# A change to a kernel

A Trainium2 kernel in raw Bass. Each change is traced through the code before it is run; then its result is given, and at the end why.

## The reference

~~~python
import numpy as np
import jax
import jax.numpy as jnp
def _softmax(x, axis=-1):
    return jax.nn.softmax(x, axis=axis)
def _gelu(x):
    return jax.nn.gelu(x, approximate=True)
def _silu(x):
    return jax.nn.silu(x)
def _sigmoid(x):
    return jax.nn.sigmoid(x)
def _layernorm(x, axis=-1, eps=1e-05):
    m = jnp.mean(x, axis=axis, keepdims=True)
    v = jnp.var(x, axis=axis, keepdims=True)
    return (x - m) / jnp.sqrt(v + eps)
def _scatter_add(tgt, idx, src, axis=0):
    return tgt.at[idx].add(src)
def _segment_sum(src, seg, n):
    return jax.ops.segment_sum(src, seg, n)
kernel_name = 'mk_rec_standalone_d1_rec_r8_596371'
def setup_inputs(seed: int=0):
    np.random.seed(seed)
    _w = jnp.asarray
    def _rec_inputs():
        import jax
        import jax.numpy as jnp
        _rk = jax.random.key(seed)
        r_state = -0.000928989 + 1.00043 * jax.random.normal(jax.random.fold_in(_rk, 1), (2048, 256), jnp.float32)
        r_token = jax.random.randint(jax.random.fold_in(_rk, 2), (2048,), 49, 31986, jnp.int32)
        return (r_state, r_token)
    r_state, r_token = _rec_inputs()
    def _L0_rec_setup():
        import jax, jax.numpy as jnp
        import numpy as np
        VOCAB = 4000
        HIDDEN = 256
        NLAYERS = 6
        BATCH = 512
        key = jax.random.key(seed)
        k1, k2, k3, k4 = jax.random.split(key, 4)
        state = jax.random.normal(k1, (BATCH, HIDDEN), dtype=jnp.float32)
        token = jax.random.randint(k2, (BATCH,), 0, VOCAB, dtype=jnp.int32)
        ih = jax.random.normal(k3, (NLAYERS, VOCAB, HIDDEN), dtype=jnp.float32) * 0.02
        hh = jax.random.normal(k4, (NLAYERS, HIDDEN, HIDDEN), dtype=jnp.float32) * 0.02
        return {'state': state, 'token': token, 'ih': ih, 'hh': hh}
    _L0_rec_all = _L0_rec_setup()
    _L0_rec_in = {k: v for k, v in _L0_rec_all.items() if k in ('ih', 'hh')}
    del _L0_rec_all
    return {'r_state': r_state, 'r_token': r_token, 'L0_rec_ih': _L0_rec_in['ih'], 'L0_rec_hh': _L0_rec_in['hh']}
def reference(r_state, r_token, L0_rec_ih, L0_rec_hh):
    import jax
    import jax.numpy as jnp
    def _L0_rec_ref(state, token, ih, hh):
        import jax, jax.numpy as jnp
        import numpy as np
        VOCAB = 4000
        HIDDEN = 256
        NLAYERS = 6
        BATCH = 512
        n_layers = ih.shape[0]
        for i in range(n_layers):
            gate = ih[i][token]
            state = jnp.tanh(state + jnp.matmul(state, hh[i]) * gate)
        return state
    y = _L0_rec_ref(r_state, r_token, L0_rec_ih, L0_rec_hh)
    return y
_drawn_inputs = setup_inputs
def setup_inputs(seed=0):
    import zlib
    import numpy as np
    out = dict(_drawn_inputs(seed))
    spreads = {}
    factors = {'L0_rec_ih': 3.854, 'L0_rec_hh': 3.835}
    for name, (base, spread) in spreads.items():
        noise = np.random.default_rng([zlib.crc32(name.encode()), seed]).standard_normal(out[name].shape)
        drawn = base * np.exp(spread * noise) if base else spread * noise
        out[name] = jnp.asarray(drawn.astype(out[name].dtype))
    for name, factor in factors.items():
        out[name] = (out[name] * factor).astype(out[name].dtype)
    return out
~~~

## The kernel

This version passes the check below.

~~~python
import concourse.bass as bass
from concourse import mybir
from contextlib import ExitStack
def gated_recurrence(nc, token, state_cols, state_rows, weights, gate_rows, out):
    fp32, fp16 = mybir.dt.float32, mybir.dt.float16
    i32, u32 = mybir.dt.int32, mybir.dt.uint32
    ALU = mybir.AluOpType
    ACT = mybir.ActivationFunctionType
    P = 128
    ROWS = token.shape[0]
    LAYERS, _, KC, HID = weights.shape
    VOCAB = gate_rows.shape[0] - (P - 1)
    TILES = ROWS // P
    PAIR = 2
    PAIRS = TILES // PAIR
    LAST = LAYERS - 1
    SPLIT = LAYERS - 1
    order = [(l, q) for l in range(LAYERS) for q in range(PAIRS)]
    at = {lq: i for i, lq in enumerate(order)}
    STEPS = len(order)
    END = STEPS - 1
    DMA_PAIRS = (1, 3, 5, 7)
    LAST_TURN = (LAST - 1, PAIRS - 1)
    TURN_LAG = 3
    HEAD_LAG, HEAD_ROWS_LAG = 3, 1
    REST_LAG, REST_ROWS_LAG = 4, 2
    LAST_ON_DVE = (3, 5, 7)
    WHOLE = 3
    ACT_FILLS = {-1: (4, 7, 10), 1: (12,), 3: (14,)}
    DVE_FILLS = {-1: (3, 5, 6, 8, 9), 0: (11,), 2: (13,), 3: (15,)}
    GROUPS = ((0, 1), (1, SPLIT))
    SUMS_AT = {0: 0, 2: 1, 3: 2, 4: 3, 5: 4}
    TOTALS_AT = {3: 0, 9: 1}
    HEADS_AT = {3: 0, 12: 1, 20: 2, 28: 3, 36: 4}
    RESTS_AT = {4: 0, 13: 1, 21: 2, 29: 3, 37: 4}
    WARM = 9
    TOP = 14
    STATE_SCALE = float(2 ** 15)
    MANTISSA, BIAS = 23, 127
    INDEX_STEPS, SCALE_STEPS = 3, 4
    LOAD_LAG = 3
    PRODUCTS, TURNED, COPIES = 3, 2, 2
    def by_dma(i):
        return order[i][0] < LAST and order[i][1] in DMA_PAIRS and order[i] != LAST_TURN
    def by_pe(i):
        return order[i][0] < LAST and not by_dma(i)
    def on_pool(i):
        layer, q = order[i]
        return layer > 0 and not (layer == LAST and q in LAST_ON_DVE)
    def pe_turns(i):
        return sum(by_pe(n) for n in range(i + 1))
    def dma_turns(i):
        return sum(by_dma(n) for n in range(i + 1))
    def pool_adds(i):
        return sum(on_pool(n) for n in range(i + 1))
    def vector_adds(i):
        return i + 1 - pool_adds(i)
    def landed(l, q):
        return 16 * (l + 1)
    def cuts(i):
        return [slice(j, j + 1) for j in range(PAIR)] if i == END else [slice(0, PAIR)]
    with ExitStack() as ctx:
        def sb(name, shape, dt):
            return ctx.enter_context(nc.sbuf_tensor(name, shape, dt))
        def ps(name, shape, dt):
            return ctx.enter_context(nc.psum_tensor(name, shape, dt))
        def sem(name):
            return ctx.enter_context(nc.semaphore(name))
        state = sb("state", [P, TILES, HID], fp32)
        first_cols = sb("first_cols", [P, PAIRS, KC, PAIR * P], fp32)
        split_cols = sb("split_cols", [P, PAIRS, 2, PAIR, KC, P], fp16)
        split_rows = sb("split_rows", [P, PAIRS, 2, PAIR, HID], fp16)
        gates = sb("gates", [P, TILES, LAYERS, HID], fp32)
        last_row = sb("last_row", [P, LAYERS * HID], fp32)
        sums = sb("sums", [P, PAIRS, PAIR, HID], fp32)
        w_full = sb("w_full", [P, LAYERS, KC * HID], fp32)
        w_head = sb("w_head", [P, SPLIT, KC * HID], fp16)
        w_rest = sb("w_rest", [P, SPLIT, KC * HID], fp16)
        w_abs = sb("w_abs", [P, KC * HID], fp32)
        w_sum = sb("w_sum", [P, SPLIT], fp32)
        w_total = sb("w_total", [P, SPLIT], fp32)
        w_expo = sb("w_expo", [P, SPLIT], i32)
        w_up = sb("w_up", [P, SPLIT], i32)
        w_down = sb("w_down", [P, SPLIT], i32)
        ones = sb("ones", [P, P], fp32)
        ident = sb("ident", [P, P], fp32)
        tok = sb("tok", [P, TILES], i32)
        wrap = sb("wrap", [P, TILES], fp32)
        tok_wrapped = sb("tok_wrapped", [P, TILES], fp32)
        index = sb("index", [P, TILES], u32)
        limit = sb("limit", [P, 1], i32)
        limit_f = sb("limit_f", [P, 1], fp32)
        products = [ps(f"products{n}", [P, PAIR, HID], fp32) for n in range(PRODUCTS)]
        turned = [ps(f"turned{n}", [P, PAIR, KC, P], fp32) for n in range(TURNED)]
        copies = [ps(f"copies{n}", [P, PAIR, HID], fp32) for n in range(COPIES)]
        spare = ps("spare", [P, PAIR, HID], fp32)
        tok_in = sem("tok_in")
        last_in = sem("last_in")
        w_in = [sem(f"w_in{l}") for l in range(LAYERS)]
        cols_in = [sem(f"cols_in{q}") for q in range(PAIRS)]
        rows_in = [sem(f"rows_in{q}") for q in range(PAIRS)]
        gates_in = [sem(f"gates_in{q}") for q in range(PAIRS)]
        act_filled = sem("act_filled")
        vector_filled = sem("vector_filled")
        ident_zero = sem("ident_zero")
        ident_ready = sem("ident_ready")
        limit_ready = sem("limit_ready")
        ones_ready = sem("ones_ready")
        index_steps = sem("index_steps")
        scale_steps = sem("scale_steps")
        w_sum_ready = sem("w_sum_ready")
        total_ready = sem("total_ready")
        w_head_ready = sem("w_head_ready")
        w_rest_ready = sem("w_rest_ready")
        product_ready = sem("product_ready")
        gated_ready = sem("gated_ready")
        vector_added = sem("vector_added")
        pool_added = sem("pool_added")
        state_ready = sem("state_ready")
        turned_ready = sem("turned_ready")
        turned_in = [sem(f"turned_in{q}") for q in range(PAIRS)]
        copy_ready = sem("copy_ready")
        head_ready = sem("head_ready")
        rest_ready = sem("rest_ready")
        head_rows_ready = sem("head_rows_ready")
        rest_rows_ready = sem("rest_rows_ready")
        stored = sem("stored")
        def pair_rows(t, q):
            return t[:, PAIR * q:PAIR * (q + 1), :]
        def product_bank(i, cut):
            return spare if cut.stop - cut.start < PAIR and cut.start > 0 else products[i % PRODUCTS]
        def turned_bank(i):
            return turned[(pe_turns(i) - 1) % TURNED]
        def copy_bank(i):
            return copies[(dma_turns(i) - 1) % COPIES]
        block = ctx.enter_context(nc.Block())
        @block.sync
        def _(sp):
            def load_cols(q):
                sp.dma_start(first_cols[:, q].rearrange("p c r -> p (c r)"),
                             state_cols[q].rearrange("k c r -> k (c r)")).then_inc(cols_in[q], 16)
            def load_rows(q):
                sp.dma_start(pair_rows(state, q), pair_rows(state_rows, q)).then_inc(rows_in[q], 16)
            def load_weights(l):
                sp.dma_start(w_full[:, l], weights[l].rearrange("p c n -> p (c n)")).then_inc(w_in[l], 16)
            sp.dma_start(tok[:, :], token.rearrange("(p t) -> p t", t=TILES)).then_inc(tok_in, 16)
            sp.dma_start(last_row[:, :], gate_rows[VOCAB - 1:]).then_inc(last_in, 16)
            load_cols(0)
            load_weights(0)
            load_cols(1)
            load_rows(0)
            for i in range(STEPS):
                if i + 2 < PAIRS:
                    sp.wait_ge(product_ready, i + 1)
                    load_cols(i + 2)
                    load_rows(i + 1)
                    if i == 0:
                        load_weights(1)
                    elif i <= 2:
                        load_weights(2 * i)
                        load_weights(2 * i + 1)
                elif i + 2 == PAIRS:
                    load_rows(i + 1)
                if i >= LOAD_LAG and by_dma(i - LOAD_LAG):
                    q = order[i - LOAD_LAG][1]
                    sp.wait_ge(rest_rows_ready, dma_turns(i - LOAD_LAG))
                    sp.dma_start_transpose(split_cols[:, q].rearrange("p s j k r -> p (s j k) r"),
                                           split_rows[:, q].rearrange("p s j n -> p (s j n)")).then_inc(turned_in[q], 16)
            out_v = out.rearrange("(p t) h -> p t h", t=TILES)
            stores = 0
            for i in range(STEPS):
                layer, q = order[i]
                if layer == LAST:
                    for n, cut in enumerate(cuts(i)):
                        stores += 1
                        sp.wait_ge(state_ready, i + 1 + n)
                        sp.dma_start(pair_rows(out_v, q)[:, cut], pair_rows(state, q)[:, cut]).then_inc(stored, 16)
            sp.wait_ge(stored, 16 * stores)
        @block.gpsimd
        def _(pool):
            nc.gpsimd.iota(limit[:, :], pattern=[[0, 1]], base=VOCAB - 1, channel_multiplier=1).then_inc(limit_ready, 1)
            nc.gpsimd.memset(ident[:, :], 0.0).then_inc(ident_zero, 1)
            pool.wait_ge(ident_zero, 1)
            nc.gpsimd.affine_select(out=ident[:, :], in_=ident[:, :], compare_op=ALU.not_equal, fill=1.0,
                                    base=0, pattern=[[-1, P]], channel_multiplier=1).then_inc(ident_ready, 1)
            pool.wait_ge(index_steps, INDEX_STEPS)
            by_act = [t for tiles in ACT_FILLS.values() for t in tiles]
            by_vector = [t for tiles in DVE_FILLS.values() for t in tiles]
            for t in range(TILES):
                offset = bass.IndirectOffsetOnAxis(ap=index[:, t:t + 1], axis=0)
                row = gates[:, t].rearrange("p l h -> p (l h)")
                if t < WHOLE:
                    pool.indirect_dma_start(row, None, gate_rows, offset).then_inc(gates_in[t // PAIR], 16)
                    continue
                if t in by_act:
                    pool.wait_ge(act_filled, by_act.index(t) + 1)
                else:
                    pool.wait_ge(vector_filled, by_vector.index(t) + 1)
                pool.indirect_dma_start(row, None, gate_rows, offset, bounds_check=VOCAB - 1,
                                        oob_is_err=False).then_inc(gates_in[t // PAIR], 16)
            for i in range(STEPS):
                if on_pool(i):
                    q = order[i][1]
                    pool.wait_ge(gated_ready, i + 1)
                    nc.gpsimd.tensor_tensor(sums[:, q], sums[:, q], pair_rows(state, q),
                                            ALU.add).then_inc(pool_added, 1)
        @block.tensor
        def _(pe):
            def first_product(q, j, bank):
                for k in range(KC):
                    last = nc.tensor.matmul(bank[:, j, :], first_cols[:, q, k, j * P:(j + 1) * P],
                                            w_full[:, 0, k * HID:(k + 1) * HID],
                                            start=(k == 0), stop=(k == KC - 1))
                return last
            def split_product(l, q, j, bank):
                terms = [(s, w, k) for k in range(KC) for s, w in ((0, w_head), (0, w_rest), (1, w_head))]
                for n, (s, w, k) in enumerate(terms):
                    last = nc.tensor.matmul(bank[:, j, :], split_cols[:, q, s, j, k, :],
                                            w[:, l - 1, k * HID:(k + 1) * HID],
                                            start=(n == 0), stop=(n == len(terms) - 1))
                return last
            def product(i):
                layer, q = order[i]
                if layer == 0:
                    pe.wait_ge(cols_in[q], 16)
                    if i == 0:
                        pe.wait_ge(w_in[0], 16)
                elif by_dma(at[layer - 1, q]):
                    pe.wait_ge(turned_in[q], landed(layer - 1, q))
                else:
                    pe.wait_ge(rest_ready, pe_turns(at[layer - 1, q]))
                if layer > 0 and q == 0:
                    pe.wait_ge(w_rest_ready, layer)
                if i >= PRODUCTS:
                    pe.wait_ge(gated_ready, i + 1 - PRODUCTS)
                for cut in cuts(i):
                    bank = product_bank(i, cut)
                    for j in range(cut.start, cut.stop):
                        last = first_product(q, j, bank) if layer == 0 else split_product(layer, q, j, bank)
                    last.then_inc(product_ready, 1)
            def turn(i):
                q = order[i][1]
                pe.wait_ge(state_ready, i + 1)
                if pe_turns(i) > TURNED:
                    pe.wait_ge(rest_ready, pe_turns(i) - TURNED)
                for j in range(PAIR):
                    for k in range(KC):
                        last = nc.tensor.transpose(turned_bank(i)[:, j, k, :],
                                                   state[:, PAIR * q + j, k * P:(k + 1) * P], ident[:, :])
                last.then_inc(turned_ready, 1)
            def totals(group):
                lo, hi = GROUPS[group]
                pe.wait_ge(w_sum_ready, hi)
                nc.tensor.matmul(spare[:, 0, lo:hi], ones[:, :], w_sum[:, lo:hi],
                                 start=True, stop=True).then_inc(total_ready, 1)
            pe.wait_ge(ones_ready, 1)
            for _ in range(WARM):
                nc.tensor.matmul(spare[:, 0, 0:P], ones[:, :], ones[:, :], start=True, stop=True)
            pe.wait_ge(ident_ready, 1)
            for i in range(STEPS):
                product(i)
                if i in TOTALS_AT:
                    totals(TOTALS_AT[i])
                if i >= TURN_LAG and by_pe(i - TURN_LAG):
                    turn(i - TURN_LAG)
        @block.scalar
        def _(act):
            def fill(t):
                act.wait_ge(last_in, 16)
                nc.scalar.activation(gates[:, t].rearrange("p l h -> p (l h)"), last_row[:, :],
                                     ACT.Copy).then_inc(act_filled, 1)
            def w_sums(l):
                act.wait_ge(w_in[1 + l], 16)
                if l >= 1:
                    act.wait_ge(w_sum_ready, l)
                nc.scalar.activation(w_abs[:, :], w_full[:, 1 + l, :], ACT.Abs,
                                     accum_out=w_sum[:, l:l + 1]).then_inc(w_sum_ready, 1)
            def w_make_head(l):
                act.wait_ge(scale_steps, (1 if l == 0 else 2) * SCALE_STEPS)
                nc.scalar.activation(w_head[:, l, :], w_full[:, 1 + l, :], ACT.Copy,
                                     scale=w_up[:, :].bitcast(fp32)[:, l:l + 1]).then_inc(w_head_ready, 1)
            def make_head(i):
                q = order[i][1]
                act.wait_ge(turned_ready, pe_turns(i))
                nc.scalar.activation(split_cols[:, q, 0], turned_bank(i)[:, :, :, :], ACT.Copy,
                                     scale=STATE_SCALE).then_inc(head_ready, 1)
            def make_head_rows(i):
                q = order[i][1]
                act.wait_ge(copy_ready, dma_turns(i))
                nc.scalar.activation(split_rows[:, q, 0], copy_bank(i)[:, :, :], ACT.Copy,
                                     scale=STATE_SCALE).then_inc(head_rows_ready, 1)
            def new_state(i):
                q = order[i][1]
                if on_pool(i):
                    act.wait_ge(pool_added, pool_adds(i))
                else:
                    act.wait_ge(vector_added, vector_adds(i))
                for n, cut in enumerate(cuts(i)):
                    if n >= 1:
                        act.wait_ge(vector_added, vector_adds(i) + n)
                    nc.scalar.activation(pair_rows(state, q)[:, cut], sums[:, q, cut], ACT.Tanh).then_inc(state_ready, 1)
                if by_dma(i):
                    if dma_turns(i) > COPIES:
                        act.wait_ge(rest_rows_ready, dma_turns(i) - COPIES)
                    nc.scalar.activation(copy_bank(i)[:, :, :], sums[:, q], ACT.Tanh).then_inc(copy_ready, 1)
            for t in ACT_FILLS[-1]:
                fill(t)
            for i in range(STEPS):
                if i >= HEAD_LAG and by_pe(i - HEAD_LAG):
                    make_head(i - HEAD_LAG)
                if i >= HEAD_ROWS_LAG and by_dma(i - HEAD_ROWS_LAG):
                    make_head_rows(i - HEAD_ROWS_LAG)
                new_state(i)
                for t in ACT_FILLS.get(i, ()):
                    fill(t)
                if i in SUMS_AT:
                    w_sums(SUMS_AT[i])
                if i in HEADS_AT:
                    w_make_head(HEADS_AT[i])
        @block.vector
        def _(dve):
            def fill(t):
                dve.wait_ge(last_in, 16)
                nc.vector.tensor_copy(gates[:, t].rearrange("p l h -> p (l h)"),
                                      last_row[:, :]).then_inc(vector_filled, 1)
            def scales(group):
                lo, hi = GROUPS[group]
                done = group * SCALE_STEPS
                dve.wait_ge(total_ready, group + 1)
                nc.vector.tensor_scalar(w_total[:, lo:hi], spare[:, 0, lo:hi], 2.0 ** -90, None,
                                        ALU.max).then_inc(scale_steps, 1)
                dve.wait_ge(scale_steps, done + 1)
                nc.vector.tensor_scalar(w_expo[:, lo:hi], w_total[:, lo:hi].bitcast(i32), 0x7F800000, None,
                                        ALU.bitwise_and).then_inc(scale_steps, 1)
                dve.wait_ge(scale_steps, done + 2)
                nc.vector.tensor_scalar(w_up[:, lo:hi], w_expo[:, lo:hi], -1.0,
                                        float((2 * BIAS + TOP) << MANTISSA),
                                        ALU.mult, ALU.add).then_inc(scale_steps, 1)
                nc.vector.tensor_scalar(w_down[:, lo:hi], w_expo[:, lo:hi], -float((TOP + 15) << MANTISSA), None,
                                        ALU.add).then_inc(scale_steps, 1)
            def w_make_rest(l):
                dve.wait_ge(w_head_ready, l + 1)
                nc.vector.scalar_tensor_tensor(out=w_rest[:, l, :], in0=w_full[:, 1 + l, :],
                                               scalar=w_up[:, :].bitcast(fp32)[:, l:l + 1], in1=w_head[:, l, :],
                                               op0=ALU.mult, op1=ALU.subtract).then_inc(w_rest_ready, 1)
            def gated(i, n, cut):
                layer, q = order[i]
                dve.wait_ge(product_ready, i + 1 + n)
                if layer == 0:
                    dve.wait_ge(gates_in[q], 16 * PAIR)
                product = product_bank(i, cut)[:, cut]
                g = pair_rows(gates, q)[:, cut, layer, :]
                if layer == 0:
                    nc.vector.tensor_tensor(sums[:, q, cut], product, g, ALU.mult).then_inc(gated_ready, 1)
                else:
                    down = w_down[:, :].bitcast(fp32)[:, layer - 1:layer]
                    nc.vector.scalar_tensor_tensor(out=sums[:, q, cut], in0=product, scalar=down, in1=g,
                                                   op0=ALU.mult, op1=ALU.mult).then_inc(gated_ready, 1)
            def add_state(i, n, cut):
                layer, q = order[i]
                dve.wait_ge(gated_ready, i + 1 + n)
                if layer == 0:
                    dve.wait_ge(rows_in[q], 16)
                nc.vector.tensor_tensor(sums[:, q, cut], sums[:, q, cut], pair_rows(state, q)[:, cut],
                                        ALU.add).then_inc(vector_added, 1)
            def make_rest(i):
                q = order[i][1]
                dve.wait_ge(head_ready, pe_turns(i))
                nc.vector.scalar_tensor_tensor(out=split_cols[:, q, 1], in0=turned_bank(i)[:, :, :, :],
                                               scalar=STATE_SCALE, in1=split_cols[:, q, 0], op0=ALU.mult,
                                               op1=ALU.subtract).then_inc(rest_ready, 1)
            def make_rest_rows(i):
                q = order[i][1]
                dve.wait_ge(head_rows_ready, dma_turns(i))
                nc.vector.scalar_tensor_tensor(out=split_rows[:, q, 1], in0=copy_bank(i)[:, :, :], scalar=STATE_SCALE,
                                               in1=split_rows[:, q, 0], op0=ALU.mult,
                                               op1=ALU.subtract).then_inc(rest_rows_ready, 1)
            nc.vector.memset(ones[:, :], 1.0).then_inc(ones_ready, 1)
            dve.wait_ge(limit_ready, 1)
            nc.vector.tensor_copy(limit_f[:, :], limit[:, :]).then_inc(limit_ready, 1)
            dve.wait_ge(tok_in, 16)
            nc.vector.tensor_scalar(wrap[:, :], tok[:, :], 0.0, float(VOCAB), ALU.is_lt,
                                    ALU.mult).then_inc(index_steps, 1)
            dve.wait_ge(index_steps, 1)
            nc.vector.tensor_tensor(tok_wrapped[:, :], tok[:, :], wrap[:, :], ALU.add).then_inc(index_steps, 1)
            dve.wait_ge(index_steps, 2)
            dve.wait_ge(limit_ready, 2)
            nc.vector.tensor_scalar(index[:, :], tok_wrapped[:, :], 0.0, limit_f[:, 0:1], ALU.max,
                                    ALU.min).then_inc(index_steps, 1)
            for t in DVE_FILLS[-1]:
                fill(t)
            for i in range(STEPS):
                for n, cut in enumerate(cuts(i)):
                    gated(i, n, cut)
                    if n == 0 and i >= REST_LAG and by_pe(i - REST_LAG):
                        make_rest(i - REST_LAG)
                    if n == 0 and i >= REST_ROWS_LAG and by_dma(i - REST_ROWS_LAG):
                        make_rest_rows(i - REST_ROWS_LAG)
                    if not on_pool(i):
                        add_state(i, n, cut)
                for t in DVE_FILLS.get(i, ()):
                    fill(t)
                if i in TOTALS_AT:
                    scales(TOTALS_AT[i])
                if i in RESTS_AT:
                    w_make_rest(RESTS_AT[i])
def kernel(**inputs):
    import numpy as _np
    import concourse.bacc as _bacc
    from concourse import mybir as _mybir
    from concourse.bass_utils import run_bass_kernel_spmd as _run
    state = _np.asarray(inputs["r_state"])
    token = _np.asarray(inputs["r_token"])
    ih = _np.asarray(inputs["L0_rec_ih"])
    hh = _np.asarray(inputs["L0_rec_hh"])
    rows, hid = state.shape
    layers, vocab, _ = ih.shape
    tiles, chunks = rows // 128, hid // 128
    gate_rows = ih.transpose(1, 0, 2).reshape(vocab, layers * hid)
    gate_rows = _np.concatenate([gate_rows, _np.repeat(gate_rows[-1:], 127, axis=0)])
    host = {
        "token": token,
        "state_cols": state.reshape(128, tiles // 2, 2, chunks, 128).transpose(1, 4, 3, 2, 0).reshape(
            tiles // 2, 128, chunks, 256),
        "state_rows": state.reshape(128, tiles, hid),
        "weights": hh.reshape(layers, chunks, 128, hid).transpose(0, 2, 1, 3),
        "gate_rows": gate_rows,
    }
    nc = _bacc.Bacc("TRN2", target_bir_lowering=False, num_devices=1)
    arrays, args = {}, []
    for name, a in host.items():
        a = _np.ascontiguousarray(a)
        arrays[f"in_{name}"] = a
        args.append(nc.dram_tensor(f"in_{name}", a.shape, _mybir.dt.from_np(a.dtype), kind="ExternalInput").ap())
    args.append(nc.dram_tensor("out_0", (rows, hid), _mybir.dt.float32, kind="ExternalOutput").ap())
    gated_recurrence(nc, *args)
    r = _run(nc, [arrays], core_ids=[0])
    return r.results[0]["out_0"]
~~~

## The check

Each version is built for the chip and then run in the instruction-level simulator with its race detector on. The run must end, and the outputs must be finite and agree with the reference within bounds. A version can fail by a data race, a semaphore race, a deadlock, NaN or inf, wrong values, a read of memory that it has not written, or a refusal by the build. The simulator fills memory that was never written with NaN and refuses most reads of bytes that still belong to an earlier tile. The race detector takes semaphore waits and drains, with what follows from them, as order. Queue order serves between TensorE's matmuls and transposes, except in the row-tile case below; on another engine it does not order a compute instruction's write after an earlier compute instruction's read, whatever the distance. It also counts as data races, when nothing orders them, two engines on one PSUM bank and 32-partition quadrant, reads included; two matmuls from different row tiles of one tiling mode into one bank and quadrant; and two Pool instructions in which different Q7 cores both read or both write the same 16 partitions, the cores being counted from each operand's start partition. A wait on an engine's compute instruction covers its earlier compute instructions. Most reads of SBUF or PSUM bytes last written under another tensor's name are refused, padding included.

## Change 1, to the kernel above

~~~diff
--- before.py
+++ after.py
@@ -1,7 +1,7 @@
 import concourse.bass as bass
 from concourse import mybir
 from contextlib import ExitStack
-def gated_recurrence(nc, token, state_cols, state_rows, weights, gate_rows, out):
+def gated_recurrence(nc, token, state_cols, weights, gate_rows, out):
     fp32, fp16 = mybir.dt.float32, mybir.dt.float16
     i32, u32 = mybir.dt.int32, mybir.dt.uint32
     ALU = mybir.AluOpType
@@ -22,22 +22,25 @@
     DMA_PAIRS = (1, 3, 5, 7)
     LAST_TURN = (LAST - 1, PAIRS - 1)
     TURN_LAG = 3
+    ROWS_LAG = 2
     HEAD_LAG, HEAD_ROWS_LAG = 3, 1
     REST_LAG, REST_ROWS_LAG = 4, 2
-    LAST_ON_DVE = (3, 5, 7)
+    LAST_ON_DVE = (3, 5, 6, 7)
     WHOLE = 3
-    ACT_FILLS = {-1: (4, 7, 10), 1: (12,), 3: (14,)}
-    DVE_FILLS = {-1: (3, 5, 6, 8, 9), 0: (11,), 2: (13,), 3: (15,)}
+    ACT_FILLS = {-1: (4, 6, 9, 11, 13), 0: (14,), 1: (15,)}
+    DVE_FILLS = {-1: (3, 5, 7, 8, 10, 12)}
     GROUPS = ((0, 1), (1, SPLIT))
-    SUMS_AT = {0: 0, 2: 1, 3: 2, 4: 3, 5: 4}
-    TOTALS_AT = {3: 0, 9: 1}
-    HEADS_AT = {3: 0, 12: 1, 20: 2, 28: 3, 36: 4}
-    RESTS_AT = {4: 0, 13: 1, 21: 2, 29: 3, 37: 4}
+    SUMS_AT = {1: 0, 3: 1, 4: 2, 5: 3, 6: 4}
+    TOTALS_AT = {4: 0, 10: 1}
+    SCALES_AT = {3: 0, 10: 1}
+    HEADS_AT = {4: 0, 13: 1, 21: 2, 29: 3, 37: 4}
+    RESTS_AT = {5: 0, 14: 1, 22: 2, 30: 3, 38: 4}
     WARM = 9
     TOP = 14
     STATE_SCALE = float(2 ** 15)
     MANTISSA, BIAS = 23, 127
     INDEX_STEPS, SCALE_STEPS = 3, 4
+    AHEAD = 3
     LOAD_LAG = 3
     PRODUCTS, TURNED, COPIES = 3, 2, 2
     def by_dma(i):
@@ -98,7 +101,7 @@
         last_in = sem("last_in")
         w_in = [sem(f"w_in{l}") for l in range(LAYERS)]
         cols_in = [sem(f"cols_in{q}") for q in range(PAIRS)]
-        rows_in = [sem(f"rows_in{q}") for q in range(PAIRS)]
+        rows_ready = sem("rows_ready")
         gates_in = [sem(f"gates_in{q}") for q in range(PAIRS)]
         act_filled = sem("act_filled")
         vector_filled = sem("vector_filled")
@@ -131,6 +134,8 @@
             return spare if cut.stop - cut.start < PAIR and cut.start > 0 else products[i % PRODUCTS]
         def turned_bank(i):
             return turned[(pe_turns(i) - 1) % TURNED]
+        def totals_bank(group):
+            return spare[:, 0, :] if group > 0 else turned[TURNED - 1][:, 0, 0, :]
         def copy_bank(i):
             return copies[(dma_turns(i) - 1) % COPIES]
         block = ctx.enter_context(nc.Block())
@@ -139,28 +144,19 @@
             def load_cols(q):
                 sp.dma_start(first_cols[:, q].rearrange("p c r -> p (c r)"),
                              state_cols[q].rearrange("k c r -> k (c r)")).then_inc(cols_in[q], 16)
-            def load_rows(q):
-                sp.dma_start(pair_rows(state, q), pair_rows(state_rows, q)).then_inc(rows_in[q], 16)
             def load_weights(l):
                 sp.dma_start(w_full[:, l], weights[l].rearrange("p c n -> p (c n)")).then_inc(w_in[l], 16)
             sp.dma_start(tok[:, :], token.rearrange("(p t) -> p t", t=TILES)).then_inc(tok_in, 16)
             sp.dma_start(last_row[:, :], gate_rows[VOCAB - 1:]).then_inc(last_in, 16)
             load_cols(0)
             load_weights(0)
-            load_cols(1)
-            load_rows(0)
-            for i in range(STEPS):
-                if i + 2 < PAIRS:
+            for q in range(1, AHEAD):
+                load_cols(q)
+            for i in range(STEPS):
+                if i + AHEAD < PAIRS:
                     sp.wait_ge(product_ready, i + 1)
-                    load_cols(i + 2)
-                    load_rows(i + 1)
-                    if i == 0:
-                        load_weights(1)
-                    elif i <= 2:
-                        load_weights(2 * i)
-                        load_weights(2 * i + 1)
-                elif i + 2 == PAIRS:
-                    load_rows(i + 1)
+                    load_cols(i + AHEAD)
+                    load_weights(i + 1)
                 if i >= LOAD_LAG and by_dma(i - LOAD_LAG):
                     q = order[i - LOAD_LAG][1]
                     sp.wait_ge(rest_rows_ready, dma_turns(i - LOAD_LAG))
@@ -243,15 +239,27 @@
                 pe.wait_ge(state_ready, i + 1)
                 if pe_turns(i) > TURNED:
                     pe.wait_ge(rest_ready, pe_turns(i) - TURNED)
+                elif pe_turns(i) == TURNED:
+                    pe.wait_ge(scale_steps, 1)
                 for j in range(PAIR):
                     for k in range(KC):
                         last = nc.tensor.transpose(turned_bank(i)[:, j, k, :],
                                                    state[:, PAIR * q + j, k * P:(k + 1) * P], ident[:, :])
                 last.then_inc(turned_ready, 1)
+            def turn_first(q):
+                if q >= 1:
+                    pe.wait_ge(vector_added, q)
+                for j in range(PAIR):
+                    for k in range(KC):
+                        last = nc.tensor.transpose(spare[:, j, k * P:(k + 1) * P],
+                                                   first_cols[:, q, k, j * P:(j + 1) * P], ident[:, :])
+                last.then_inc(rows_ready, 1)
             def totals(group):
                 lo, hi = GROUPS[group]
                 pe.wait_ge(w_sum_ready, hi)
-                nc.tensor.matmul(spare[:, 0, lo:hi], ones[:, :], w_sum[:, lo:hi],
+                if group > 0:
+                    pe.wait_ge(vector_added, PAIRS)
+                nc.tensor.matmul(totals_bank(group)[:, lo:hi], ones[:, :], w_sum[:, lo:hi],
                                  start=True, stop=True).then_inc(total_ready, 1)
             pe.wait_ge(ones_ready, 1)
             for _ in range(WARM):
@@ -259,6 +267,8 @@
             pe.wait_ge(ident_ready, 1)
             for i in range(STEPS):
                 product(i)
+                if 0 <= i - ROWS_LAG < PAIRS:
+                    turn_first(i - ROWS_LAG)
                 if i in TOTALS_AT:
                     totals(TOTALS_AT[i])
                 if i >= TURN_LAG and by_pe(i - TURN_LAG):
@@ -327,7 +337,7 @@
                 lo, hi = GROUPS[group]
                 done = group * SCALE_STEPS
                 dve.wait_ge(total_ready, group + 1)
-                nc.vector.tensor_scalar(w_total[:, lo:hi], spare[:, 0, lo:hi], 2.0 ** -90, None,
+                nc.vector.tensor_scalar(w_total[:, lo:hi], totals_bank(group)[:, lo:hi], 2.0 ** -90, None,
                                         ALU.max).then_inc(scale_steps, 1)
                 dve.wait_ge(scale_steps, done + 1)
                 nc.vector.tensor_scalar(w_expo[:, lo:hi], w_total[:, lo:hi].bitcast(i32), 0x7F800000, None,
@@ -360,8 +370,9 @@
                 layer, q = order[i]
                 dve.wait_ge(gated_ready, i + 1 + n)
                 if layer == 0:
-                    dve.wait_ge(rows_in[q], 16)
-                nc.vector.tensor_tensor(sums[:, q, cut], sums[:, q, cut], pair_rows(state, q)[:, cut],
+                    dve.wait_ge(rows_ready, q + 1)
+                old = spare if layer == 0 else pair_rows(state, q)
+                nc.vector.tensor_tensor(sums[:, q, cut], sums[:, q, cut], old[:, cut],
                                         ALU.add).then_inc(vector_added, 1)
             def make_rest(i):
                 q = order[i][1]
@@ -400,8 +411,8 @@
                         add_state(i, n, cut)
                 for t in DVE_FILLS.get(i, ()):
                     fill(t)
-                if i in TOTALS_AT:
-                    scales(TOTALS_AT[i])
+                if i in SCALES_AT:
+                    scales(SCALES_AT[i])
                 if i in RESTS_AT:
                     w_make_rest(RESTS_AT[i])
 def kernel(**inputs):
@@ -422,7 +433,6 @@
         "token": token,
         "state_cols": state.reshape(128, tiles // 2, 2, chunks, 128).transpose(1, 4, 3, 2, 0).reshape(
             tiles // 2, 128, chunks, 256),
-        "state_rows": state.reshape(128, tiles, hid),
         "weights": hh.reshape(layers, chunks, 128, hid).transpose(0, 2, 1, 3),
         "gate_rows": gate_rows,
     }
~~~

### Trace

Step 1. Hunks in order.
- Signature: `state_rows` dropped.
- Constants: `ROWS_LAG`, `AHEAD`, `SCALES_AT` added. Fill, sum, total, head and rest tables shifted. `LAST_ON_DVE` gains 6.
- Semaphores: `rows_in[q]` removed, `rows_ready` added.
- `totals_bank`: `turned[1]` for group 0, `spare` for group 1.
- Sync: row loads removed, column and weight loads re-spaced.
- Tensor: `turn` gains a wait on `scale_steps`. `turn_first` transposes `first_cols` into `spare`. `totals` gains a wait on `vector_added`.
- Vector: `scales` reads `totals_bank`, and the layer-0 `add_state` reads `spare`. `SCALES_AT` drives `scales`.
- Host: `state_rows` removed from the dict.

Step 2. Sizes: 16 tiles, 8 pairs, 6 layers, 48 steps. PSUM holds 3+2+2+1 = 8 tensors of 2 KiB, as before. The host dict gives token, state_cols, weights, gate_rows, then out, which matches the new signature.

Step 3. Does the transpose produce the right rows? `state_cols[q]` is indexed (hid in chunk, chunk, j*128+p), holding state row p*16+2q+j. Transposing `first_cols[:, q, k, j*P:(j+1)*P]` gives partition p, free hid, placed at `spare[:, j, k*P:(k+1)*P]`. That is the old `pair_rows(state, q)` layout. Input, identity and output are all fp32 and 128x128, and each piece lies in one bank. No accumulation is open in this bank while the transposes run, so cleared written-bits do no harm. Every element of `spare[:, 0:2]` is written by the four transposes before `rows_ready`.

Step 4. Are its inputs ready? `turn_first(q)` runs at PE step q+2. `product(q)` has already waited `cols_in[q]`, 16, and `ident_ready` is waited before the loop. Closed.

Step 5. Can PE and Vector meet in the `spare` bank? PE writes pair 0 at step 2, after its own warm matmuls. For q=1, `pe.wait_ge(vector_added, q)` needs 1, which is the add of step 0. Layer 0 never uses Pool, so `vector_added` = q+1 exactly after add q. Pair 4 waits for 4 and pair 7 waits for 7. The reader waits `rows_ready`, q+1. Group 1 totals wait `vector_added` 8, past the last such read; `scales(1)` waits `total_ready` 2. The final half product in `spare` follows `gated_ready` 45, and a wait on that Vector instruction covers the earlier `scales(1)` read. Each handover has its wait.

Step 6. What about group 0 in `turned[1]`? `turn(0)` uses `turned[0]` (count 1) at PE step 3. The totals matmul writes `turned[1]` column 0 at PE step 4 after `w_sum_ready` 1. Vector reads it after `total_ready` 1 and increments `scale_steps`. `turn(2)` at PE step 5 has `pe_turns` 2, so the `elif` waits `scale_steps` 1. ScalarE touches `turned[1]` only after `turned_ready` 2. No unordered pair exists in this bank.

Step 7. Could Vector's step 3 lock with PE? Vector add 3 needs `rows_ready` 4, from PE step 5.
- PE step 4: `product(4)` needs `gated_ready` 2, `turn_first(2)` needs `vector_added` 2, and totals need `w_sum_ready` 1.
- That sum comes at ScalarE step 1 after `new_state(1)`, which needs add 1, which needs `rows_ready` 2 from PE step 3. Its weights are `w_in[1]`, issued by sync after `product_ready` 1.
- PE step 5: `product(5)` needs `gated_ready` 3. `turn_first(3)` needs `vector_added` 3, and it precedes `turn(2)`.

So add 3 proceeds, then `scales(0)` releases `turn(2)`. The placement of `turn_first` before `turn` matters here, and the printed order is the safe one.

Step 8. Steps 4 to 7.
- Vector 4: `make_rest(0)` needs `head_ready` 1 at ScalarE 3. Add 4 needs PE 6, reached after `turn(2)`, whose `state_ready` 3 and `scale_steps` 1 already stand.
- ScalarE 4: `make_head_rows(3)`, `new_state(4)`, then `w_make_head(0)` with `scale_steps` 4.
- Vector 5: `make_rest_rows(3)` needs the row head issued at the start of ScalarE 4. Add 5 needs PE 7, where `product(7)` needs `gated_ready` 5 and `turn_first(5)` needs `vector_added` 5. Then `w_make_rest(0)`.
- PE 8: `product(8)` needs `rest_ready` 1, `w_rest_ready` 1 (end of Vector 5) and `gated_ready` 6. Then `turn_first(6)` frees add 6.
- PE 9: `product(9)` needs `turned_in[1]`, whose DMA transpose sync issues at i=4 after `rest_rows_ready` 1 (Vector 3), and `gated_ready` 7. Then `turn_first(7)` needs `vector_added` 7 and frees add 7.

No cycle appears, although two layer-1 products now sit ahead of the last layer-0 adds.

Step 9. Later moves. PE step 10 waits `w_sum_ready` 5, from ScalarE step 6, and `vector_added` 8. Vector step 10 needs only `product(10)`, issued before those totals. Heads at 13, 21, 29, 37 and rests at 14, 22, 30, 38 precede products 16, 24, 32, 40. `w_make_head(1)` waits `scale_steps` 8, available at Vector 10.

Step 10. Is the w_down read ordered on Vector? `gated(8)` waits `product_ready` 9. PE waited `w_rest_ready` 1, Vector's rest waited `w_head_ready` 1, and ScalarE waited `scale_steps` 4. The chain covers the `w_down` write, and group 1 follows the same route with 8.

Step 11. Loads. `range(1, AHEAD)` gives columns 1 and 2. i=0..4 gives columns 3..7 and weights 1..5. Column 3 is issued after `product_ready` 1 and needed by `product(3)`. Weight 5 is needed at ScalarE 6 and issued after `product_ready` 5. At sync i=4 the loads precede the wait on `rest_rows_ready`.

Step 12. Fills. ScalarE has 4,6,9,11,13,14,15 and Vector has 3,5,7,8,10,12: all of 3..15, once each, ascending, so the Pool counts match. Tile 15 waits ScalarE step 1, which needs adds 0 and 1, hence tiles 0..3 only. Those gathers precede it in Pool order.

Step 13. Does anyone still read `state` before it is written? Layer 0 takes `old = spare`. `turn` and the later adds follow the Tanh writes. The write by Tanh in layer 0 has no earlier reader or DMA to race.

Step 14. Pair 6 of the last layer, i=46. `on_pool` is false and both counters derive from it; 8 layer-0 adds plus pairs 3, 5, 6 make `vector_adds(46)` = 11. The old state came from Tanh of step 38, ordered through `state_ready`, `turned_ready`, `head_ready` and `rest_ready`. The END cuts then wait for 12 and 13, matching two more adds.

Step 15. Operand rules. The layer-0 add has `sums` in SBUF and `spare` in PSUM, and the Trainium skill's PSUM page allows one PSUM tensor input for VectorE. It runs on Vector, never Pool. The new semaphore, `rows_ready`, has one incrementing engine.

Step 16. Weighing: no fault was found. The riskiest new access is the layer-0 read of `spare` between successive transposes, closed by `pe.wait_ge(vector_added, q)` and `dve.wait_ge(rows_ready, q + 1)`. The second risk, totals in `turned[1]`, is closed by `pe.wait_ge(scale_steps, 1)`. The forecast is a pass.

Verdict before the run: it passes the check (chance of passing: 92 in 100).

### Result

The version passed the check. It also gave the right result on a Trainium2 chip.

## Why change 1 passed

A near version deadlocked:

~~~text
DeadlockException: Deadlock detected!
simulate(): machine quiescent with 31 timeline(s) still parked — deadlock:
  core 0 I-1103: parked on SemWait { wait: SyncWait { sync_type: semaphore, id: 139, ant_name: Some("vector_added"), wait_mode: sem_ge_imm, wait_value: Some(5), wait_reg: None }, receive_overhead_ns: 8 }
  core 0 I-1376: parked on SemWait { wait: SyncWait { sync_type: semaphore, id: 116, ant_name: Some("rows_ready"), wait_mode: sem_ge_imm, wait_value: Some(5), wait_reg: None }, receive_overhead_ns: 7 }
[cut]
~~~

From that version to this one:

~~~diff
--- before.py
+++ after.py
@@ -33,6 +33,7 @@
     SUMS_AT = {1: 0, 3: 1, 4: 2, 5: 3, 6: 4}
     TOTALS_AT = {4: 0, 10: 1}
-    HEADS_AT = {5: 0, 13: 1, 21: 2, 29: 3, 37: 4}
-    RESTS_AT = {6: 0, 14: 1, 22: 2, 30: 3, 38: 4}
+    SCALES_AT = {3: 0, 10: 1}
+    HEADS_AT = {4: 0, 13: 1, 21: 2, 29: 3, 37: 4}
+    RESTS_AT = {5: 0, 14: 1, 22: 2, 30: 3, 38: 4}
     WARM = 9
     TOP = 14
@@ -411,6 +412,6 @@
                 for t in DVE_FILLS.get(i, ()):
                     fill(t)
-                if i in TOTALS_AT:
-                    scales(TOTALS_AT[i])
+                if i in SCALES_AT:
+                    scales(SCALES_AT[i])
                 if i in RESTS_AT:
                     w_make_rest(RESTS_AT[i])
~~~

The weak place is the new loan of `turned[1]` to the group 0 totals. In `turn(2)`, at PE step 5, `pe.wait_ge(scale_steps, 1)` holds PE until Vector has read them. PE can therefore reach `turn_first(4)` at step 6 only after `scales(0)` has begun.

`SCALES_AT = {3: 0, 10: 1}` keeps this safe. Vector runs `scales(0)` after add 3, which needs `rows_ready` 4. PE gives that in `turn_first(3)` at step 5, placed before `turn(2)`. The totals themselves come at PE step 4.

The near version called `scales` under `if i in TOTALS_AT`, at Vector step 4 and after add 4. Add 4 needs `rows_ready` 5 from PE step 6, while PE would stand in `turn(2)` waiting for `scale_steps` 1. I-1376, parked on `rows_ready` 5, is likely that add. I-1103, parked on `vector_added` 5, is likely ScalarE's `new_state(4)`. PE's own wait is not in the printed part of the message. The rule comes from the code: each engine's stream meets its waits in order, so a wait must not precede the work that releases it.

The trace in hindsight. The forecast was right. Steps 7 and 8 decided it: add 3, then `scales(0)`, then `turn(2)`, then PE step 6 for add 4. Step 7 also saw that `turn_first` must precede `turn`.

Step 9 is false in "Vector step 10 needs only `product(10)`". Before `scales(1)`, Vector also runs `make_rest(6)`, which waits `head_ready` 4. ScalarE gives it at the start of step 9, after PE's `turn(6)` at step 9, so no cycle follows.

The clean run settles the doubts about `spare` handovers and the shifted tables. No step rested on left-out lines.

To carry over. When a PSUM bank is lent to a new use and its next writer gains a wait, list the releasing engine's earlier waits in stream order, and check that none needs work the waiting engine issues after that wait.
